# A change to a kernel

A Trainium2 kernel in raw Bass. Each change is traced through the code before it is run; then its result is given, and at the end why.

## The inputs

From the reference program:

~~~python
kernel_name = 'mk_macaron_d2_jaxref_r8_f82ae6'
~~~

The reference program's inputs, by name, type and shape:

~~~text
L0_attn_x: float32 [8, 512, 128]
L0_attn_q_w1: float32 [128, 128]
L0_attn_q_b1: float32 [128]
L0_attn_q_w2: float32 [128, 128]
L0_attn_q_b2: float32 [128]
L0_attn_k_w1: float32 [128, 128]
L0_attn_k_b1: float32 [128]
L0_attn_k_w2: float32 [128, 128]
L0_attn_k_b2: float32 [128]
L0_attn_v_w: float32 [128, 128]
L0_attn_v_b: float32 [128]
L0_attn_g_w: float32 [128, 128]
L0_attn_g_b: float32 [128]
L0_attn_p_w: float32 [128, 128]
L0_attn_p_b: float32 [128]
L0_ffn_gate_w: float32 [128, 24]
L0_ffn_gate_b: float32 [24]
L0_ffn_w1: float32 [24, 128, 512]
L0_ffn_b1: float32 [24, 512]
L0_ffn_w2: float32 [24, 512, 128]
L0_ffn_b2: float32 [24, 128]
L1_attn_wq: float32 [128, 128]
L1_attn_wk: float32 [128, 128]
L1_attn_wv: float32 [128, 128]
L1_ffn_router_w: float32 [128, 8]
L1_ffn_router_b: float32 [8]
L1_ffn_sw1: float32 [128, 256]
L1_ffn_sb1: float32 [256]
L1_ffn_sw2: float32 [256, 128]
L1_ffn_sb2: float32 [128]
L1_ffn_rw1: float32 [8, 128, 256]
L1_ffn_rb1: float32 [8, 256]
L1_ffn_rw2: float32 [8, 256, 128]
L1_ffn_rb2: float32 [8, 128]
~~~

## The kernel

This version passes the check below. Parts that the changes do not touch are left out, as marked.

~~~python
from collections import defaultdict, namedtuple
from contextlib import ExitStack
import concourse.bass as bass
import numpy as np
from concourse import mybir
F32 = mybir.dt.float32
F16 = mybir.dt.float16
I32 = mybir.dt.int32
ALU = mybir.AluOpType
ACT = mybir.ActivationFunctionType
AX = mybir.AxisListType
VECTOR, SYNC = mybir.EngineType.DVE, mybir.EngineType.SP
P = 128
D = 128
BATCHES, SEQ = 8, 512
STREAMS = 2
SB = BATCHES // STREAMS
BT = SEQ // P
NT = SB * BT
# ... lines 20 to 26 stand in the diff
HEAD_SCALE = HEAD_DIM ** -0.5
ATTN_SCALE = D ** -0.5
# ... lines 29 to 34 stand in the diff
        self.name, self.E, self.H, self.teams = name, experts, hidden, teams
        self.chunks = hidden // P
# ... lines 37 to 39 left out
        self.tiles = -(-bound // BT) * BT
# ... lines 41 to 47 stand in the diff
        return range(team * self.members, (team + 1) * self.members)
    def rows(self, team):
        return range(team * self.groups, (team + 1) * self.groups)
L0 = Layer("l0", 24, 512, 1)
L1 = Layer("l1", 8, 256, 2)
MAX_TILES = max(l.tiles * l.teams for l in (L0, L1))
assert L1.tiles <= L0.tiles and L0.teams == 1
LAYER = [L0, L0, L1, L1]
ROUNDS = len(LAYER)
MATS = ["q1", "k1", "v", "g", "q2", "k2", "p", "wq", "wq_swap", "wk", "wk_swap", "wv"]
def columns(widths):
    at, out = 0, {}
    for name, n in widths:
        out[name] = (at, at + n)
        at += n
# ... lines 63 to 74 stand in the diff
PE, SC, VE, GP, SY, DMA = "TensorE", "ScalarE", "VectorE", "GpSimd", "SyncE", "DMA"
# ... lines 76 to 78 left out
RAW_BUFFERS = 8
# ... lines 80 to 87 left out
W1_PARTS = [Ev("w1_0", 0, 0, e) for e in range(L0.E)] + [Ev("w1_1", 0, 0, u) for u in range(L1.E // L1.unit)]
# ... lines 89 to 95 stand in the diff
    return [(SY, 0.45, 0.0), (DMA, kib / 250, 2.0)]
def work(ev):
    layer = LAYER[min(ev.p, ROUNDS - 1)]
    n = layer.E * layer.nt / 1000
    unit = layer.unit
# ... lines 101 to 110 stand in the diff
        "r_soft": [[(VE, 0.6, 0.1), (SC, 1.6, 0.1)]], "r_norm": [[(VE, 0.7, 0.1)]],
# ... lines 112 to 114 left out
        "scatter": [[(GP, 1.27 * TOP_K * layer.nt, 2.2)]], "gather": [[(GP, 1.27 * TOP_K * BT, 2.4)]], "add": [[(VE, 2.4, 0.1)]],
# ... lines 116 to 122 stand in the diff
        "la_mix": [[(PE, 1.1, 0.2), (VE, 1.6, 0.1), (SY, 0.45, 0.0), (DMA, 1.5, 2.0)]], "la_moved": [[(SY, 0.45, 0.0), (DMA, 1.5, 2.0)]],
# ... lines 124 to 133 left out
        self.at, self.before, self.landings = {}, {}, {None: 0}
# ... lines 135 to 138 left out
    def take(self, user, landings=1):
        self.at[user], self.before[user] = self.free.pop(0)
        self.landings[user] = self.landings[self.before[user]] + landings
    def give(self, user):
        self.free.append((self.at[user], user))
# ... lines 144 to 147 left out
    def __init__(self, steps, rank, parent=None):
        self.steps, self.rank, self.parent, self.children = steps, rank, parent, 0
Sleep = namedtuple("Sleep", "time")
Take = namedtuple("Take", "pool users landings")
Await = namedtuple("Await", "keys")
Join = namedtuple("Join", "courses")
Run = namedtuple("Run", "ev hooks")
class Plan:
# ... lines 156 to 159 left out
        self.late_sets, self.raw = Pool(0), Pool(RAW_BUFFERS)
        self.turned, self.second, self.blocks, self.hid, self.y = Pool(4), Pool(5), Pool(5), Pool(3), Pool(2)
        self.tensor = Pool(1)
        self.now, self.count, self.events, self.done, self.waiting, self.kept = 0.0, 0, [], set(), [], STREAMS
        for rank, steps in [((-1,), self.prepare())] + [((s,), self.stream(s)) for s in range(STREAMS)]:
# ... lines 165 to 174 left out
    def spawn(self, steps, rank, parent=None):
        process = Process(steps, rank, parent)
        self.at(self.now, lambda: self.advance(process))
# ... lines 178 to 211 left out
    def give(self, pool, user):
        pool.give(user)
        self.serve(pool)
# ... lines 215 to 217 left out
    def mark(self, key):
        self.done.add(key)
        self.look()
# ... lines 221 to 250 left out
        _, _, length, ev, ended = first
# ... lines 252 to 258 left out
    def stage(self, kind, s, p, i, hooks=None):
        ev, hooks = Ev(kind, s, p, i), dict(hooks or {})
        n, reader = BANKS.get(kind, (0, None))
        users = [(ev, j) for j in range(n)]
        if n:
            yield Take(self.banks, users, 1)
        if reader:
            more = hooks.get(reader)
            def read():
                for user in users:
                    self.give(self.banks, user)
                if more:
                    more()
            hooks[reader] = read
        yield Run(ev, hooks)
    def prepare(self):
        def load(kind, s=0, i=0):
            yield from self.stage(kind, s, 0, i)
            self.mark((kind, s, i))
        def part(n):
# ... lines 279 to 287 stand in the diff
            self.spawn(load("load_x", 0, b), rank)
        for kind in ("load_const", "load_weights", "load_half", "zero"):
# ... lines 290 to 294 left out
        yield Sleep(9.0)
# ... lines 296 to 306 stand in the diff
            yield from load("zero", 1, i)
            yield Sleep(self.now + ZERO_PACE)
# ... lines 309 to 313 left out
    def normed(self, role, s, p, b):
        norm, turn = Ev("norm_" + role, s, p, b), Ev("turn_" + role, s, p, b)
# ... lines 316 to 337 left out
        layer, turn = LAYER[p], Ev("turn_g", s, p, b)
# ... lines 339 to 353 left out
        for user in users:
# ... lines 355 to 357 left out
        user = Ev("set", s, p, b)
# ... lines 359 to 377 left out
        yield Join([self.stage(kind, s, p, b, read) for kind in ("ca_q", "ca_k", "ca_v")])
        for kind in ("ca_score", "ca_flip", "ca_out"):
# ... lines 380 to 396 left out
        layer, user = LAYER[p], Ev("set", s, p, SB)
        turn = lambda kind, hooks=None: self.stage(kind, s, p, team, hooks)
# ... lines 399 to 427 left out
        layer = LAYER[p]
        per_group = BT // layer.unit
        units = range(team * layer.units, (team + 1) * layer.units)
        rank, turn = (2 * p + s, 3, team), Ev("experts", s, p, team)
# ... lines 432 to 480 left out
        for unit in units:
# ... lines 482 to 497 left out
        yield Join([self.team(s, p, team) for team in range(LAYER[p].teams)])
# ... lines 499 to 511 left out
        yield Join([self.batch(s, p, b) for b in LAYER[min(p, ROUNDS - 1)].batches(team)])
# ... lines 513 to 523 left out
    def __init__(self, sem, order, raises, s=None):
        self.sem, self.value, self.raises = sem, {}, raises
        total = 0
        for ev in order:
# ... lines 528 to 530 left out
    def after(self, ev, j=None):
        n = self.raises[ev.kind] if j is None else j + 1
        return self, self.value[ev] + n
    def after_all(self, evs):
        return self, max(self.after(ev)[1] for ev in evs)
class Lane:
    def __init__(self, engine):
        self.do, self.passed = engine, {}
    def wait_ge(self, signal, value):
        if self.passed.get(signal, 0) < value:
            self.passed[signal] = value
            self.do.wait_ge(signal.sem, value)
class Landing:
    def __init__(self, sem, pool):
        self.sem, self.pool = sem, pool
    def after(self, user):
        return self, 16 * self.pool.landings[user]
def spans(n):
    return [slice(P * i, P * i + P) for i in range(n)]
def tiles(ap, n=BT):
# ... lines 551 to 557 stand in the diff
        def sb(name, shape, dt):
            return ctx.enter_context(nc.sbuf_tensor(name, shape, dt))
        def bank(name, shape=(P, SEQ), dt=F32):
            return ctx.enter_context(nc.psum_tensor(name, list(shape), dt))
        def slots(name, n, shape=(SEQ,), dt=F32):
            mem = sb(name, [P, n, *shape], dt)
            return [mem[:, i] for i in range(n)]
        x_res = [sb(f"x_res{s}", [P, NT, D], F32) for s in range(STREAMS)]
# ... lines 566 to 572 stand in the diff
        share = [sb(f"share{s}", [P, TOP_K, NT], F32) for s in range(STREAMS)]
        tile_expert = [sb(f"tile_expert{s}", [1, 2, MAX_TILES], I32) for s in range(STREAMS)]
# ... lines 575 to 589 stand in the diff
        route_wide = slots("route_wide", STREAMS * L1.teams, (4 * L1.E * L1.nt + L1.E // 2,))
# ... lines 591 to 594 left out
        rows_dram = [[nc.dram_tensor(f"rows{s}_{n}", [(L1.tiles if n else L0.tiles) * P, 2 * D], F16, kind="Internal").ap()
                      for n in range(L1.teams)] for s in range(STREAMS)]
        y_dram = {layer: [[nc.dram_tensor(f"y_{layer.name}{s}_{n}", [layer.tiles * P, D], F32, kind="Internal").ap()
                           for n in range(layer.teams)] for s in range(STREAMS)] for layer in (L0, L1)}
# ... lines 599 to 606 stand in the diff
            return half[:, HCOL[name][0]:HCOL[name][1]]
        def block_of(layer, e):
            return block_parts(blocks[layer][:, e * layer.block:(e + 1) * layer.block], layer.H)
# ... lines 610 to 613 left out
        def bank_of(ev, j=0):
            return banks[plan.banks.at[ev, j]]
# ... lines 616 to 620 left out
        def xn_of(role, ev):
            return xn_mem[plan.xn.at[Ev("norm_" + role, *ev[1:])]]
        def xt_of(role, ev):
            return xt_mem[plan.xt.at[Ev("turn_" + role, *ev[1:])]]
        def halves(rows):
            return rows.bitcast(F16).rearrange("p (t h d) -> p t h d", t=BT, h=2)
        def raw_of(ev):
            return plan.raw.at[Ev("w1" + ev.kind[5:], *ev[1:])]
# ... lines 629 to 645 left out
        def signal(name, engine, s=None, **raises):
            return Signal(ctx.enter_context(nc.semaphore(name)), plan.order[engine], raises, s)
# ... lines 648 to 651 left out
        class Loaded:
# ... lines 653 to 659 stand in the diff
        rows_zeroed = [[Loaded(f"rows_zeroed{s}_{n}") for n in range(L1.teams)] for s in range(STREAMS)]
# ... lines 661 to 681 left out
        rows_high = signals("rows_high", SC, turn_g=1)
# ... lines 683 to 688 left out
        w1_high = signal("w1_high", SC, split_0=1, split_1=L1.unit)
# ... lines 690 to 692 left out
        rows_low = signals("rows_low", VE, turn_g=1)
# ... lines 694 to 700 stand in the diff
        counted = signals("counted", VE, r_rank=1)
# ... lines 702 to 717 left out
        zero_made = signal("zero_made", GP, zeros=1)
        def split_of(ev):
            return Ev("split" + ev.kind[2:], *ev[1:])
        w1_splits = [split_of(ev) for ev in W1_PARTS]
        def bank_read(ev, j):
# ... lines 723 to 728 stand in the diff
                return shared_gelu[s].after(ev, j)
# ... lines 730 to 776 left out
        def before_set(lane, ev, b):
            pool, user = plan.sets_for(ev.p), Ev("set", ev.s, ev.p, b)
# ... lines 779 to 784 stand in the diff
                        lane.wait_ge(zeroed, zero_landings(s, n))
# ... lines 786 to 799 left out
        def tensor_program():
            t = Lane(nc.tensor)
            def bank_free(ev, j=0):
                old = plan.banks.before[ev, j]
                if old:
                    t.wait_ge(*bank_read(*old))
            def turn(ev, role):
                xn, bk = xn_of(role, ev), bank_of(ev)
                t.wait_ge(*norm_done[ev.s].after(Ev("norm_" + role, *ev[1:])))
                t.wait_ge(const_loaded, 16)
                bank_free(ev)
# ... lines 811 to 816 stand in the diff
                t.wait_ge(*xt_done[ev.s].after(Ev("turn_g", *ev[1:])))
                t.wait_ge(weights_loaded, 16)
# ... lines 819 to 822 left out
            def shared1(ev):
                xt = xt_of("g", ev)
                t.wait_ge(*xt_done[ev.s].after(Ev("turn_g", *ev[1:])))
                t.wait_ge(weights_loaded, 16)
# ... lines 827 to 855 left out
                t.do.matmul(bk[0:1, 0:P], ej, ccol("ident"), start=True, stop=True).then_inc(tiles_named[ev.s].sem, 1)
# ... lines 857 to 934 left out
            def layer1(ev):
                layer = LAYER[ev.p]
                H, C = layer.H, layer.chunks
                first = ev.i * layer.unit
                rows, bring = Ev("fetch", ev.s, ev.p, first // BT), Ev("bring", *ev[1:])
                X = turned_mem[plan.turned.at[rows]].bitcast(F16).rearrange("p (h t n) -> p t h n", t=BT, h=2)
                blk, hb = expert_block[plan.blocks.at[bring]], bank_of(ev)
                t.wait_ge(*fetch_landed[plan.turned.at[rows]].after(rows))
                t.wait_ge(*block_copied[ev.s].after(bring))
# ... lines 944 to 950 stand in the diff
                        t.do.matmul(out, high[:, at], xl, start=False, stop=False)
                        m = t.do.matmul(out, low[:, at], xh, start=False, stop=True)
                m.then_inc(hidden_made[ev.s].sem, 1)
            def layer2(ev):
                layer = LAYER[ev.p]
                H, C = layer.H, layer.chunks
                first = ev.i * layer.unit
                l1, bring, group = Ev("l1", *ev[1:]), Ev("bring", *ev[1:]), Ev("out", ev.s, ev.p, first // BT)
                blk, second = expert_block[plan.blocks.at[bring]], second_mem[plan.second.at[bring]]
                hid, ob = hid_mem[plan.hid.at[l1]], bank_of(group)
                t.wait_ge(*hidden_gelu[ev.s].after(l1))
                t.wait_ge(*second_landed[plan.second.at[bring]].after(bring))
                t.wait_ge(*bias_split.after(Ev("bias", 0, 0, 0)))
                bank_free(group)
                for j in range(layer.unit):
                    out = ob[:, D * ((first + j) % BT):D * ((first + j) % BT) + D]
                    select = block_parts(blk[:, j * layer.block:(j + 1) * layer.block], H)[2]
                    t.do.matmul(out, select, bcol("b2_0" if layer is L0 else "b2_1"), start=True, stop=False)
                    for c in range(C):
                        at = slice(j * H + c * P, j * H + c * P + P)
                        m = t.do.matmul(out, hid[:, at], second[:, at], start=False, stop=(c == C - 1))
# ... lines 972 to 978 stand in the diff
# ... lines 979 to 1014 left out
        def scalar_program():
            a = Lane(nc.scalar)
            def copy_turned(ev, role):
# ... lines 1018 to 1022 left out
                a.do.activation(xt, bank_of(ev)[:, :], ACT.Copy).then_inc(xt_done[ev.s].sem, 1)
# ... lines 1024 to 1031 stand in the diff
                    a.wait_ge(*attn_made[ev.s].after(Ev("ca_out", *ev[1:])))
# ... lines 1033 to 1051 left out
            def linear_soft(ev):
# ... lines 1053 to 1057 left out
                for j, mag in enumerate(mags):
                    a.wait_ge(*attn_exp[ev.s].after(ev, j))
                    a.do.activation(mag, mag, ACT.Ln, bias=ccol("one")).then_inc(attn_exp[ev.s].sem, 1)
            def causal_v(ev):
                before_set(a, ev, ev.i)
                a.wait_ge(*attn_made[ev.s].after(ev))
                a.do.activation(set_of(ev, ev.i)[0][4], bank_of(ev)[:, :], ACT.Copy).then_inc(attn_copy[ev.s].sem, 1)
            def causal_exp(ev):
                mem, small = set_of(ev, ev.i)
                a.wait_ge(*score_topped[ev.s].after(ev))
                for i, at, col in SCORE_TILES:
                    probs, _ = score_parts(mem, i)
                    e = a.do.activation(probs, bank_of(ev, at)[:, col:col + P * i + P], ACT.Exp, bias=small[:, BT + i:BT + i + 1],
                                        scale=ATTN_SCALE, accum_out=small[:, 2 * BT + i:2 * BT + i + 1])
                    e.then_inc(attn_exp[ev.s].sem, 1)
            def causal_flip(ev):
                mem, _ = set_of(ev, ev.i)
                for i, at, col in SCORE_TILES:
                    _, flipped = score_parts(mem, i)
                    a.wait_ge(*attn_made[ev.s].after(ev, last_in_bank(at)))
# ... lines 1078 to 1102 stand in the diff
                ob = bank_of(Ev("out", *ev[1:]))
                a.wait_ge(*expert_out[ev.s].after(Ev("l2", ev.s, ev.p, (ev.i + 1) * BT // layer.unit - 1)))
# ... lines 1105 to 1107 left out
                a.do.activation(y_mem[plan.y.at[ev]], ob[:, :], ACT.Copy).then_inc(y_copied[ev.s].sem, 1)
# ... lines 1109 to 1139 left out
        def vector_program():
            v = Lane(nc.vector)
            steps = [0]
            def then(m):
                m.then_inc(step.sem, 1)
                steps[0] += 1
                v.wait_ge(step, steps[0])
            def x_current(ev):
                old = x_written(ev)
                if old is None:
                    v.wait_ge(x_loaded[ev.s][ev.i], 16)
# ... lines 1151 to 1181 stand in the diff
                stats, mean_var, rstd, var, sq = sm[:, 0:24], sm[:, 24:32], sm[:, 32:36], sm[:, 36:40], sm[:, 40:44]
# ... lines 1183 to 1189 left out
                for i in range(BT):
# ... lines 1191 to 1202 stand in the diff
                elif old:
                    turn = Ev("turn_" + old.kind[-1], *old[1:])
                    v.wait_ge(*turned[old.s].after(turn))
                    if turn.kind == "turn_g":
                        v.wait_ge(*rows_high[old.s].after(turn))
                        v.wait_ge(*rows_low[old.s].after(turn))
# ... lines 1209 to 1212 left out
            def low_rows(ev):
# ... lines 1214 to 1220 stand in the diff
                E = layer.E
# ... lines 1222 to 1249 left out
            def route_top(ev):
                layer, (team, k) = LAYER[ev.p], divmod(ev.i, TOP_K)
                E = layer.E
# ... lines 1253 to 1270 left out
            def route_rank(ev):
                E = LAYER[ev.p].E
# ... lines 1273 to 1279 left out
            def route_slot(ev):
                layer = LAYER[ev.p]
                E = layer.E
# ... lines 1283 to 1292 left out
                then(v.do.tensor_tensor_scan(end, hcol("ones")[:, 0:E], need, 0.0, ALU.mult, ALU.add))
# ... lines 1294 to 1307 left out
            def route_end(ev):
                layer = LAYER[ev.p]
                E = layer.E
# ... lines 1311 to 1356 left out
            def bring_block(ev, place):
# ... lines 1358 to 1364 stand in the diff
                    v.wait_ge(*expert_out[old.s].after(Ev("l2", *old[1:])))
# ... lines 1366 to 1431 left out
            def causal_top(ev):
# ... lines 1433 to 1442 left out
                v.do.tensor_scalar(neg, top, -ATTN_SCALE, None, ALU.mult).then_inc(score_topped[ev.s].sem, 1)
# ... lines 1444 to 1457 left out
            for ev in plan.order[VE]:
# ... lines 1459 to 1466 stand in the diff
                    norm(ev)
# ... lines 1468 to 1514 left out
                    causal_out(ev)
# ... lines 1516 to 1524 stand in the diff
                if ev.p == 0 or ev.i > 0 and ev.p == LAYER.index(L1):
# ... lines 1526 to 1530 left out
                for b in LAYER[ev.p].batches(ev.i):
                    rows = rows_mem[SB * s + b].bitcast(F16)
# ... lines 1533 to 1563 left out
        def sync_program():
            y = Lane(nc.sync)
            def load(ev):
                layer = (L0, L1)[ev.i % 2]
                if ev.kind == "load_x":
                    x = x_res[ev.s][:, BT * ev.i:BT * ev.i + BT, :]
                    y.do.dma_start(x, x_view(x_in, ev.s, ev.i)).then_inc(x_loaded[ev.s][ev.i].sem, 16)
                elif ev.kind == "load_const":
                    y.do.dma_start(const[:, :], const_in).then_inc(const_loaded.sem, 16)
                elif ev.kind == "load_weights":
                    y.do.dma_start(weights[:, :], w_in).then_inc(weights_loaded.sem, 16)
# ... lines 1575 to 1593 stand in the diff
                n, groups = zeroed_groups(ev)
                y.wait_ge(*zero_made.after(Ev("zeros", 0, 0, 0)))
                dst = rows_dram[ev.s][n][groups[0] * SEQ:(groups[-1] + 1) * SEQ].rearrange("(n p a) c -> p n (a c)", p=P, a=BT)
                src = zeros.bitcast(F16).unsqueeze(1).to_broadcast([P, len(groups), BT * 2 * D])
                y.do.dma_start(dst, src).then_inc(rows_zeroed[ev.s][n].sem, 16)
# ... lines 1599 to 1631 left out
            def store_y(ev):
# ... lines 1633 to 1641 left out
                y.do.dma_start(dst, tiles(y_mem[slot])).then_inc(y_stored[slot].sem, 16)
# ... lines 1643 to 1656 left out
            for ev in plan.order[SY]:
# ... lines 1658 to 1665 stand in the diff
                    load_w1(ev, L1, w1_1)
# ... lines 1667 to 1688 left out
def constants():
# ... lines 1690 to 1704 left out
    put("rev1", (L1.E - np.arange(L1.E)).astype(f)[None, :])
# ... lines 1706 to 1718 stand in the diff
    from concourse.bass_utils import run_bass_kernel_spmd
    a = {k: np.asarray(v) for k, v in inputs.items()}
    swap = np.arange(D) ^ 1
    turn = np.arange(D).reshape(HEADS, HEAD_DIM).T.ravel()
# ... lines 1723 to 1729 left out
    for name, m in (("gate_w0", a["L0_ffn_gate_w"]), ("gate_w1", a["L1_ffn_router_w"]),
# ... lines 1731 to 1748 stand in the diff
    args.append(nc.dram_tensor("out_0_dram", (BATCHES, SEQ, D), F32, kind="ExternalOutput").ap())
# ... lines 1750 to 1752 left out
~~~

## The check

Each version is built for the chip and then run in the instruction-level simulator with its race detector on. The run must end, and the outputs must be finite and agree with the reference within bounds. A version can fail by a data race, a semaphore race, a deadlock, NaN or inf, wrong values, a read of memory that it has not written, or a refusal by the build. The simulator fills memory that was never written with NaN and refuses most reads of bytes that still belong to an earlier tile.

## Change 1, to the kernel above

~~~diff
--- before.py
+++ after.py
@@ -20,7 +20,6 @@
 TOP_K = 2
 EPS = 1e-5
 RSQRT_GUESS = 0x5F3759DF
-NEWTON_STEPS = 3
 SIGN_BIT = -0x80000000
 HEADS = 16
 HEAD_DIM = D // HEADS
@@ -29,6 +28,7 @@
 X_SCALE = 32.0
 W_SCALE = 32.0
 SEL_VALUE = 4.0
+LAST = D - 1
 LOW_ROW = 32
 class Layer:
     def __init__(self, name, experts, hidden, teams):
@@ -41,7 +41,7 @@
         self.unit = SEQ // hidden
         self.units = self.tiles // self.unit
         self.groups = self.tiles // BT
-        self.block = hidden + P // 2 + self.chunks
+        self.block = hidden + P // 2
     def team(self, b):
         return b // self.members
     def batches(self, team):
@@ -63,12 +63,14 @@
     return out, at
 WCOL, WCOLS = columns([(m, D) for m in MATS] + [
     ("gate_w0", L0.E), ("gate_w1", L1.E), ("gate_b0", L0.E), ("gate_b1", L1.E),
-    ("sw1", L1.H), ("sw2", L1.chunks * D), ("q_b1", 1), ("k_b1", 1), ("v_b", 1), ("g_b", 1), ("sb1", L1.chunks),
-    ("b1_0", L0.E * L0.chunks), ("b1_1", L1.E * L1.chunks)])
-BCOL, BCOLS = columns([("b2_0", D), ("b2_1", D), ("q_b2", D), ("k_b2", D), ("p_b", D), ("sb2", D)])
+    ("sw1", L1.H), ("sw2", L1.chunks * D), ("q_b1", 1), ("k_b1", 1), ("v_b", 1), ("g_b", 1), ("sb1", L1.chunks)])
+BCOL, BCOLS = columns([("b2_0", D), ("b2_1", D), ("q_b2", D), ("k_b2", D), ("p_b", D), ("sb2", D),
+                       ("w1_last0", L0.H), ("w1_last1", L1.H)])
+BIAS_KEPT = BCOL["w1_last0"][0]
+BIAS_PIECES = [(lo, min(lo + SEQ, end)) for start, end in ((0, BIAS_KEPT), (BIAS_KEPT, BCOLS)) for lo in range(start, end, SEQ)]
 CCOL, CCOLS = columns([("ident", P), ("heads", D), ("causal", P), ("cos", SEQ), ("sin", SEQ),
                        ("carry0", L0.E * L0.nt), ("carry1", L1.E * L1.nt), ("rev0", L0.E), ("rev1", L1.E), ("iota", 1), ("one", 1)])
-HCOL, HCOLS = columns([("ident", P), ("before", P), ("ones", P), ("select", L0.E * P)])
+HCOL, HCOLS = columns([("before", P), ("ones", P), ("select", L0.E * P), ("select_cut", L0.E * P)])
 HALF_KEPT = HCOL["select"][0]
 LATE_SETS, LATE_ROWS = 4, 1
 Ev = namedtuple("Ev", "kind s p i")
@@ -89,7 +91,7 @@
 def last_in_bank(at):
     return max(n for n, tile in enumerate(SCORE_TILES) if tile[1] == at)
 BANKS = {"turn_a": (1, SC), "turn_g": (1, SC), "score": (1, VE), "shared1": (2, SC), "shared2": (1, VE), "r_rank": (1, None),
-         "r_end": (1, None), "l1": (1, SC), "la_qk": (2, SC), "la_vg": (2, SC), "la_second": (2, None), "la_heads": (1, VE),
+         "r_end": (1, None), "l1": (1, SC), "split_0": (1, VE), "split_1": (1, VE), "la_qk": (2, SC), "la_vg": (2, SC), "la_second": (2, None), "la_heads": (1, VE),
          "la_mix": (2, VE), "la_out": (1, VE), "ca_q": (2, VE), "ca_k": (2, VE), "ca_v": (1, SC), "ca_score": (SCORE_BANKS, SC),
          "ca_flip": (SCORE_BANKS, SC), "ca_out": (1, VE)}
 def copied(kib):
@@ -101,10 +103,11 @@
     fixed = {
         "load_x": [copied(310)], "load_const": [copied(930)], "load_weights": [copied(1140)], "load_half": [copied(200)],
         "load_select": [copied(1500)],
-        "bias": [copied(400) + [(VE, 4.0, 0.1)]], "b1": [[(VE, 0.4, 0.1)]],
-        "w1_0": [copied(220)], "w1_1": [copied(220)], "split_0": [[(SC, 0.6, 0.1), (VE, 0.7, 0.1)]], "split_1": [[(SC, 0.7, 0.1), (VE, 0.8, 0.1)]],
+        "load_bias": [copied(800)], "load_cut": [copied(800)], "bias": [[(VE, 6.5, 0.1)]],
+        "w1_0": [copied(220)], "w1_1": [copied(220)], "split_0": [[(PE, 1.15, 0.2), (SC, 0.6, 0.1), (VE, 0.7, 0.1)]],
+        "split_1": [[(PE, 1.2, 0.2), (SC, 0.7, 0.1), (VE, 0.8, 0.1)]],
         "zeros": [[(GP, 0.5, 0.1)]], "zero": ev.kind == "zero" and [copied(290 * len(zeroed_groups(ev)[1]))],
-        "norm_a": [[(VE, 4.5, 0.1)]], "norm_g": [[(VE, 4.5, 0.1)]],
+        "norm_a": [[(VE, 4.0, 0.1)]], "norm_g": [[(VE, 4.0, 0.1)]],
         "turn_a": [[(PE, 0.5, 0.2), (SC, 0.55, 0.15)]], "turn_g": [[(PE, 0.5, 0.2), (SC, 1.1, 0.15), (VE, 0.7, 0.1)]],
         "score": [[(PE, 0.55, 0.2), (VE, 0.2, 0.1)]],
         "shared1": [[(PE, 1.85, 0.2), (SC, 1.3, 0.15)]], "shared2": [[(PE, 2.1, 0.2), (VE, 0.7, 0.1)]],
@@ -116,7 +119,7 @@
         "regs": [[(VE, 1.2, 0.1)], [(SY, 1.2, 0.1)]],
         "bring": [[(VE, 0.47 if unit == 1 else 0.6, 0.1)], [(SY, 0.45 * unit + 0.08, 0.0), (DMA, 1.1, 2.0)]],
         "fetch": [[(SY, 1.3, 0.0), (DMA, 1.1, 2.0)]],
-        "l1": [[(PE, 0.75, 0.22), (SC, 1.08, 0.16)]], "l2": [[(PE, 1.04 if unit == 1 else 1.09, 0.22)]], "ystore": [[(SC, 0.55, 0.15)] + copied(256)],
+        "l1": [[(PE, 0.75, 0.22), (SC, 0.62, 0.16)]], "l2": [[(PE, 1.04 if unit == 1 else 1.09, 0.22)]], "ystore": [[(SC, 0.55, 0.15)] + copied(256)],
         "la_qk": [[(PE, 1.85, 0.2), (SC, 1.3, 0.15)]], "la_vg": [[(PE, 1.85, 0.2), (SC, 1.3, 0.15)]],
         "la_second": [[(PE, 2.4, 0.2), (VE, 1.4, 0.1)]], "la_soft": [[(SC, 5.0, 0.15), (VE, 1.4, 0.1)]],
         "la_heads": [[(PE, 1.0, 0.2), (VE, 0.2, 0.1)]],
@@ -279,9 +282,8 @@
             ev = W1_PARTS[n]
             yield Take(self.raw, [ev], 1)
             yield from self.stage(*ev)
-            yield Await([("scatter", 0, 0)])
-            yield from self.stage("split" + ev.kind[2:], 0, 0, ev.i)
-            self.give(self.raw, ev)
+            yield Await(["bias"])
+            yield from self.stage("split" + ev.kind[2:], 0, 0, ev.i, {PE: lambda: self.give(self.raw, ev)})
         rank = (-1,)
         self.spawn(self.stage("zeros", 0, 0, 0), rank)
         for b in range(SB):
@@ -296,11 +298,11 @@
         for b in range(SB):
             self.spawn(load("load_x", 1, b), rank)
         yield Sleep(15.0)
-        self.spawn(load("load_select"), rank)
-        yield Await([("scatter", 0, 0)])
-        yield Sleep(self.now + 2.0)
-        self.spawn(load("bias"), (0, 1))
-        self.spawn(self.stage("b1", 0, 0, 0), (0, 1))
+        for kind in ("load_bias", "load_cut", "load_select"):
+            self.spawn(load(kind), rank)
+        yield Await([("scatter", 0, 0), ("load_bias", 0, 0), ("load_cut", 0, 0)])
+        yield from self.stage("bias", 0, 0, 0)
+        self.mark("bias")
         yield Join(parts[RAW_BUFFERS:])
         self.mark("split")
         for i in range(len(ZERO_PARTS[1])):
@@ -551,7 +553,7 @@
     return ap.rearrange("p (t c) -> p t c", t=n)
 def block_parts(words, hidden):
     v = words.bitcast(F16)
-    return v[:, 0:hidden], v[:, hidden:2 * hidden], v[:, 2 * hidden:2 * hidden + P], words[:, hidden + P // 2:]
+    return v[:, 0:hidden], v[:, hidden:2 * hidden], v[:, 2 * hidden:2 * hidden + P]
 def macaron_program(nc, x_in, w_in, bias_in, const_in, half_in, w1_0, w2_0, w1_1, w2_1, x_out):
     with ExitStack() as ctx:
         plan = Plan()
@@ -566,7 +568,7 @@
         weights = sb("weights", [P, WCOLS], F32)
         const = sb("const", [P, CCOLS], F32)
         half = sb("half", [P, HALF_KEPT], F16)
-        bias = sb("bias", [P, BCOLS], F16)
+        bias = sb("bias", [P, BIAS_KEPT], F16)
         blocks = {layer: sb(f"blocks_{layer.name}", [P, layer.E * layer.block], F32) for layer in (L0, L1)}
         expert_block = slots("expert_block", plan.blocks.n, (max(l.block * l.unit for l in (L0, L1)),))
         slot_index = [sb(f"slot_index{s}", [P, TOP_K, NT], I32) for s in range(STREAMS)]
@@ -575,15 +577,20 @@
         xn_mem, xt_mem = slots("xn", 2), slots("xt", 2)
         set_mem = slots("set", EARLY_SETS, (EARLY_BUFFERS, SEQ))
         zeros = set_mem[-1][:, 0]
+        startup = set_mem[1].rearrange("p n c -> p (n c)").bitcast(F16)
+        select_cut, w1_last = startup[:, 0:L0.E * P], startup[:, L0.E * P:L0.E * P + BCOLS - BIAS_KEPT]
         late = blocks[L0][:, 0:(6 * LATE_SETS + 2 * LATE_ROWS) * SEQ].rearrange("p (n c) -> p n c", c=SEQ)
         late_set_mem = [late[:, 6 * i:6 * i + 6] for i in range(LATE_SETS)]
         xn_mem += [late[:, 6 * LATE_SETS + i] for i in range(LATE_ROWS)]
         xt_mem += [late[:, 6 * LATE_SETS + LATE_ROWS + i] for i in range(LATE_ROWS)]
-        rows_mem = slots("rows_sent", STREAMS * SB)
+        rows_sent = sb("rows_sent", [P, STREAMS * SB, SEQ], F32)
+        rows_mem = [rows_sent[:, i] for i in range(STREAMS * SB)]
         score_mem = slots("scores", STREAMS, (L0.E * NT,))
         got_mem = slots("got", plan.got.n)
         turned_mem = slots("turned", plan.turned.n)
-        second_mem, hid_mem, y_mem = slots("second", plan.second.n), slots("hid", plan.hid.n), slots("y", plan.y.n)
+        second_mem, hid_mem = slots("second", plan.second.n), slots("hid", plan.hid.n)
+        y_pair = sb("y", [P, plan.y.n * SEQ], F32)
+        y_mem = [y_pair[:, i * SEQ:(i + 1) * SEQ] for i in range(plan.y.n)]
         raw_mem = hid_mem + second_mem
         norm_mem = slots("norm", 2, (48,))
         route_small = {L0: slots("route_l0", STREAMS, (2, 96)), L1: slots("route_l1", STREAMS * L1.teams, (2, 40))}
@@ -599,8 +606,10 @@
         heads_dram = [nc.dram_tensor(f"heads{i}", [HEADS, D, SEQ // HEADS], F32, kind="Internal").ap() for i in range(BATCHES)]
         def wcol(name):
             return weights[:, WCOL[name][0]:WCOL[name][1]]
+        def bias_part(lo, hi):
+            return bias[:, lo:hi] if lo < BIAS_KEPT else w1_last[:, lo - BIAS_KEPT:hi - BIAS_KEPT]
         def bcol(name):
-            return bias[:, BCOL[name][0]:BCOL[name][1]]
+            return bias_part(*BCOL[name])
         def ccol(name):
             return const[:, CCOL[name][0]:CCOL[name][1]]
         def hcol(name):
@@ -653,7 +662,7 @@
             def __init__(self, name):
                 self.sem = ctx.enter_context(nc.semaphore(name))
         x_loaded = [[Loaded(f"x_loaded{s}_{b}") for b in range(SB)] for s in range(STREAMS)]
-        const_loaded, weights_loaded, half_loaded, bias_loaded = (Loaded(n + "_loaded") for n in ("const", "weights", "half", "bias"))
+        const_loaded, weights_loaded, half_loaded, bias_loaded, cut_loaded = (Loaded(n + "_loaded") for n in ("const", "weights", "half", "bias", "cut"))
         HALF_DONE = 2 * 16
         select_loaded = {layer: Loaded(f"select_loaded_{layer.name}") for layer in (L0, L1)}
         raw_loaded = landing("raw_loaded", plan.raw)
@@ -694,7 +703,7 @@
         scores_done = signals("scores_done", VE, score=1)
         x_done = signals("x_done", VE, shared2=1, add=2, la_out=1, ca_out=1)
         bias_split = signal("bias_split", VE, bias=1)
-        b1_placed = signal("b1_placed", VE, b1=2)
+        w1_part = signal("w1_part", PE, split_0=1, split_1=1)
         w1_low = signal("w1_low", VE, split_0=1, split_1=L1.unit)
         exp_asked = signals("exp_asked", VE, r_soft=1)
         gap_made = signals("gap_made", VE, r_gap=1)
@@ -723,6 +732,8 @@
             s, kind = ev.s, ev.kind
             if kind in ("turn_a", "turn_g"):
                 return xt_done[s].after(ev)
+            if kind in ("split_0", "split_1"):
+                return w1_low.after(ev)
             if kind == "score":
                 return scores_done[s].after(ev)
             if kind == "shared1":
@@ -779,6 +790,8 @@
             old = pool.before[user]
             if old:
                 lane.wait_ge(*set_read(old))
+            elif pool.at[user] == 1:
+                lane.wait_ge(*w1_low.after_all(w1_splits))
             elif pool.at[user] == EARLY_SETS - 1:
                 for s, teams in enumerate(rows_zeroed):
                     for n, zeroed in enumerate(teams):
@@ -811,6 +824,19 @@
                 for at in spans(BT):
                     m = t.do.transpose(bk[:, at], xn[:, at], ccol("ident"))
                 m.then_inc(turned[ev.s].sem, 1)
+            def cut_last(ev, layer):
+                part = Ev("w1" + ev.kind[5:], *ev[1:])
+                bk, raw, last = bank_of(ev), raw_mem[plan.raw.at[part]], bcol("w1_last0" if layer is L0 else "w1_last1")
+                t.wait_ge(const_loaded, 16)
+                t.wait_ge(cut_loaded, 16)
+                t.wait_ge(*bias_split.after(Ev("bias", 0, 0, 0)))
+                t.wait_ge(*raw_loaded[plan.raw.at[part]].after(part))
+                bank_free(ev)
+                for i in range(layer.unit):
+                    e, at = ev.i * layer.unit + i, slice(i * layer.H, (i + 1) * layer.H)
+                    t.do.matmul(bk[:, at], ccol("ident"), raw[:, at], start=True, stop=False)
+                    m = t.do.matmul(bk[:, at], select_cut[:, P * e:P * e + P], last, start=False, stop=True)
+                m.then_inc(w1_part.sem, 1)
             def score(ev):
                 layer = LAYER[ev.p]
                 xt, bk, E = xt_of("g", ev), bank_of(ev), layer.E
@@ -944,7 +970,7 @@
                 bank_free(ev)
                 for j in range(layer.unit):
                     xh, xl = X[:, (first + j) % BT, 0, :], X[:, (first + j) % BT, 1, :]
-                    high, low, _, _ = block_parts(blk[:, j * layer.block:(j + 1) * layer.block], H)
+                    high, low, _ = block_parts(blk[:, j * layer.block:(j + 1) * layer.block], H)
                     for c, at in enumerate(spans(C)):
                         out = hb[:, j * H + c * P:j * H + c * P + P]
                         t.do.matmul(out, high[:, at], xh, start=True, stop=False)
@@ -972,7 +998,9 @@
                 m.then_inc(expert_out[ev.s].sem, 1)
             for ev in plan.order[PE]:
                 kind = ev.kind if ev else None
-                if kind in ("turn_a", "turn_g"):
+                if kind in ("split_0", "split_1"):
+                    cut_last(ev, L0 if kind == "split_0" else L1)
+                elif kind in ("turn_a", "turn_g"):
                     turn(ev, kind[-1])
                 elif kind == "score":
                     score(ev)
@@ -1024,8 +1052,8 @@
             def high_rows(ev):
                 if ev.p > 0:
                     a.wait_ge(scattered[ev.s][ev.i], SCATTERS * ev.p)
-                high = halves(rows_mem[SB * ev.s + ev.i])[:, :, 0, :]
-                a.do.activation(high, tiles(xn_of("g", ev)), ACT.Copy, scale=X_SCALE).then_inc(rows_high[ev.s].sem, 1)
+                high = halves(rows_mem[SB * ev.s + ev.i])[:, :, 0, 0:LAST]
+                a.do.activation(high, tiles(xn_of("g", ev))[:, :, 0:LAST], ACT.Copy, scale=X_SCALE).then_inc(rows_high[ev.s].sem, 1)
             def shared1(ev):
                 before_set(a, ev, ev.i)
                 if ev.p == 3:
@@ -1078,25 +1106,18 @@
                     m = a.do.activation(flipped, bank_of(ev, at)[:, col:col + P * i + P], ACT.Copy)
                     m.then_inc(attn_copy[ev.s].sem, 1)
             def split_w1(ev, layer):
-                raw = raw_mem[raw_of(ev)]
-                a.wait_ge(*raw_loaded[raw_of(ev)].after(Ev("w1" + ev.kind[5:], *ev[1:])))
+                bk = bank_of(ev)
+                a.wait_ge(*w1_part.after(ev))
                 for i in range(layer.unit):
                     high = block_of(layer, ev.i * layer.unit + i)[0]
-                    a.do.activation(high, raw[:, i * layer.H:(i + 1) * layer.H], ACT.Copy, scale=W_SCALE).then_inc(w1_high.sem, 1)
+                    a.do.activation(high, bk[:, i * layer.H:(i + 1) * layer.H], ACT.Copy, scale=W_SCALE).then_inc(w1_high.sem, 1)
             def hidden(ev):
-                layer = LAYER[ev.p]
-                H, C = layer.H, layer.chunks
-                blk = expert_block[plan.blocks.at[Ev("bring", *ev[1:])]]
                 hid, hb = hid_mem[plan.hid.at[ev]], bank_of(ev)
                 a.wait_ge(*hidden_made[ev.s].after(ev))
                 old = plan.hid.before[ev]
                 if old:
                     a.wait_ge(*expert_out[old.s].after(Ev("l2", *old[1:])))
-                for j in range(layer.unit):
-                    b1 = block_parts(blk[:, j * layer.block:(j + 1) * layer.block], H)[3]
-                    for c in range(C):
-                        at = slice(j * H + c * P, j * H + c * P + P)
-                        m = a.do.activation(hid[:, at], hb[:, at], ACT.Gelu, bias=b1[:, c:c + 1], scale=1 / (X_SCALE * W_SCALE))
+                m = a.do.activation(hid, hb[:, :], ACT.Gelu, scale=1 / (X_SCALE * W_SCALE))
                 m.then_inc(hidden_gelu[ev.s].sem, 1)
             def copy_y(ev):
                 layer = LAYER[ev.p]
@@ -1151,31 +1172,25 @@
                 else:
                     v.wait_ge(*x_done[ev.s].after(old))
             def split_biases(ev):
-                raw, high = turned_mem, y_mem[1].bitcast(F16)
+                raw, high = turned_mem, y_pair.bitcast(F16)
                 v.do.memset(bias[:, :], 0.0)
-                v.wait_ge(bias_loaded, 32)
-                pieces = [(lo, min(lo + SEQ, BCOLS)) for lo in range(0, BCOLS, SEQ)]
-                for lo, hi in pieces:
-                    m = v.do.tensor_scalar(high[:, lo:hi], raw[lo // SEQ][:, 0:hi - lo], 1 / SEL_VALUE, None, ALU.mult)
+                v.do.memset(w1_last, 0.0)
+                v.wait_ge(bias_loaded, 16 * len(BIAS_PIECES))
+                for r, (lo, hi) in enumerate(BIAS_PIECES):
+                    m = v.do.tensor_scalar(high[:, lo:hi], raw[r][:, 0:hi - lo], 1 / SEL_VALUE, None, ALU.mult)
                 then(m)
                 low = slice(LOW_ROW, 2 * LOW_ROW)
-                for lo, hi in pieces:
-                    v.do.tensor_copy(bias[0:LOW_ROW, lo:hi], high[0:LOW_ROW, lo:hi])
-                    m = v.do.scalar_tensor_tensor(bias[low, lo:hi], raw[lo // SEQ][low, 0:hi - lo], 1 / SEL_VALUE, high[low, lo:hi],
-                                                  ALU.mult, ALU.subtract)
+                for r, (lo, hi) in enumerate(BIAS_PIECES):
+                    part = bias_part(lo, hi)
+                    v.do.tensor_copy(part[0:LOW_ROW], high[0:LOW_ROW, lo:hi])
+                    m = v.do.scalar_tensor_tensor(part[low], raw[r][low, 0:hi - lo], 1 / SEL_VALUE, high[low, lo:hi], ALU.mult, ALU.subtract)
                 m.then_inc(bias_split.sem, 1)
-            def place_b1(ev):
-                v.wait_ge(weights_loaded, 16)
-                for layer, name in ((L0, "b1_0"), (L1, "b1_1")):
-                    dst = blocks[layer][:, :].rearrange("p (e c) -> p e c", e=layer.E)[:, :, layer.block - layer.chunks:layer.block]
-                    v.do.tensor_copy(dst, wcol(name).rearrange("p (e c) -> p e c", e=layer.E)).then_inc(b1_placed.sem, 1)
             def split_w1(ev, layer):
-                raw = raw_mem[raw_of(ev)]
-                v.wait_ge(*raw_loaded[raw_of(ev)].after(Ev("w1" + ev.kind[5:], *ev[1:])))
+                bk = bank_of(ev)
                 for i in range(layer.unit):
-                    high, low, _, _ = block_of(layer, ev.i * layer.unit + i)
+                    high, low, _ = block_of(layer, ev.i * layer.unit + i)
                     v.wait_ge(*w1_high.after(ev, i))
-                    m = v.do.scalar_tensor_tensor(low, raw[:, i * layer.H:(i + 1) * layer.H], W_SCALE, high, ALU.mult, ALU.subtract)
+                    m = v.do.scalar_tensor_tensor(low, bk[:, i * layer.H:(i + 1) * layer.H], W_SCALE, high, ALU.mult, ALU.subtract)
                     m.then_inc(w1_low.sem, 1)
             def norm(ev):
                 sm, xn, x = norm_mem[plan.norms.at[ev]], xn_mem[plan.xn.at[ev]], x_res[ev.s]
@@ -1191,12 +1206,14 @@
                     m = v.do.bn_aggr(mean_var[:, 2 * i:2 * i + 2], stats[:, 6 * i:6 * i + 6])
                 then(m)
                 then(v.do.tensor_scalar(var, mean_var.rearrange("p (t v) -> p t v", v=2)[:, :, 1], EPS, None, ALU.add))
-                then(v.do.tensor_scalar(rstd.bitcast(I32), var.bitcast(I32), 1, None, ALU.logical_shift_right))
-                then(v.do.tensor_scalar(rstd.bitcast(I32), rstd.bitcast(I32), -1.0, float(RSQRT_GUESS), ALU.mult, ALU.add))
-                for _ in range(NEWTON_STEPS):
-                    then(v.do.tensor_tensor(sq, rstd, rstd, ALU.mult))
-                    then(v.do.scalar_tensor_tensor(sq, sq, -0.5, var, ALU.mult, ALU.mult))
-                    then(v.do.scalar_tensor_tensor(rstd, sq, 1.5, rstd, ALU.add, ALU.mult))
+                then(v.do.tensor_scalar(rstd.bitcast(I32), var.bitcast(I32), -0.5, float(RSQRT_GUESS), ALU.mult, ALU.add))
+                then(v.do.tensor_tensor(sq, rstd, rstd, ALU.mult))
+                then(v.do.tensor_tensor(sq, sq, var, ALU.mult))
+                then(v.do.scalar_tensor_tensor(sq, sq, -10 / 3, sq, ALU.add, ALU.mult))
+                then(v.do.scalar_tensor_tensor(rstd, sq, 5.0, rstd, ALU.add, ALU.mult))
+                then(v.do.tensor_tensor(sq, rstd, rstd, ALU.mult))
+                then(v.do.scalar_tensor_tensor(sq, sq, -0.5 * (3 / 8) ** 3, var, ALU.mult, ALU.mult))
+                then(v.do.scalar_tensor_tensor(rstd, sq, 1.5 * 3 / 8, rstd, ALU.add, ALU.mult))
                 old = plan.xn.before[ev]
                 if old and old.kind == "bring":
                     v.wait_ge(*block_copied[old.s].after(old))
@@ -1214,7 +1231,8 @@
                 rows = halves(rows_mem[SB * ev.s + ev.i])
                 v.wait_ge(*norm_done[ev.s].after(Ev("norm_g", *ev[1:])))
                 v.wait_ge(*rows_high[ev.s].after(ev))
-                m = v.do.scalar_tensor_tensor(rows[:, :, 1, :], tiles(xn_of("g", ev)), X_SCALE, rows[:, :, 0, :], ALU.mult, ALU.subtract)
+                high, low = rows[:, :, 0, 0:LAST], rows[:, :, 1, 0:LAST]
+                m = v.do.scalar_tensor_tensor(low, tiles(xn_of("g", ev))[:, :, 0:LAST], X_SCALE, high, ALU.mult, ALU.subtract)
                 m.then_inc(rows_low[ev.s].sem, 1)
             def score(ev):
                 layer = LAYER[ev.p]
@@ -1358,7 +1376,6 @@
                 layer = LAYER[ev.p]
                 blk = expert_block[plan.blocks.at[ev]]
                 v.wait_ge(*w1_low.after_all(w1_splits))
-                v.wait_ge(*b1_placed.after(Ev("b1", 0, 0, 0)))
                 v.wait_ge(select_loaded[layer], 16)
                 old = plan.blocks.before[ev]
                 if old:
@@ -1459,8 +1476,6 @@
                 kind = ev.kind if ev else None
                 if kind == "bias":
                     split_biases(ev)
-                elif kind == "b1":
-                    place_b1(ev)
                 elif kind in ("split_0", "split_1"):
                     split_w1(ev, L0 if kind == "split_0" else L1)
                 elif kind in ("norm_a", "norm_g"):
@@ -1516,9 +1531,13 @@
         def gpsimd_program():
             g = Lane(nc.gpsimd)
             def zero(ev):
+                last = rows_sent.bitcast(F16).rearrange("p n (t h d) -> p (n t) h d", t=BT, h=2)[:, :, :, LAST]
+                g.do.memset(last[:, :, 0], X_SCALE)
+                g.do.memset(last[:, :, 1], 0.0)
                 g.do.memset(zeros, 0.0).then_inc(zero_made.sem, 1)
             def scatter(ev):
                 s, sent = ev.s, [Ev("turn_g", ev.s, ev.p, b) for b in LAYER[ev.p].batches(ev.i)]
+                g.wait_ge(*zero_made.after(Ev("zeros", 0, 0, 0)))
                 g.wait_ge(*rows_high[s].after_all(sent))
                 g.wait_ge(*rows_low[s].after_all(sent))
                 g.wait_ge(*slots_ready[s].after(Ev("r_slot", *ev[1:])))
@@ -1575,19 +1594,21 @@
                 elif ev.kind == "load_half":
                     y.do.dma_start(half[:, :], half_in[:, 0:HALF_KEPT]).then_inc(half_loaded.sem, 16)
                     y.do.dma_start(first_select, half_in[:, HALF_KEPT:HALF_KEPT + P]).then_inc(half_loaded.sem, 16)
+                elif ev.kind == "load_cut":
+                    lo, hi = HCOL["select_cut"]
+                    y.do.dma_start(select_cut, half_in[:, lo:hi]).then_inc(cut_loaded.sem, 16)
+                elif ev.kind == "load_bias":
+                    for r, (lo, hi) in enumerate(BIAS_PIECES):
+                        y.do.dma_start(turned_mem[r][:, 0:hi - lo], bias_in[:, lo:hi]).then_inc(bias_loaded.sem, 16)
                 elif ev.kind == "load_select":
                     dst = blocks[layer][:, :].bitcast(F16).rearrange("p (e c) -> p e c", e=layer.E)[:, :, 2 * layer.H:2 * layer.H + P]
                     src = half_in[:, HALF_KEPT:HALF_KEPT + layer.E * P].rearrange("p (e c) -> p e c", c=P)
                     y.do.dma_start(dst, src).then_inc(select_loaded[layer].sem, 16)
-            def load_biases(ev):
-                for r, lo in enumerate(range(0, BCOLS, SEQ)):
-                    hi = min(lo + SEQ, BCOLS)
-                    y.do.dma_start(turned_mem[r][:, 0:hi - lo], bias_in[:, lo:hi]).then_inc(bias_loaded.sem, 16)
             def load_w1(ev, layer, source):
                 raw, n = plan.raw.at[ev], layer.unit
                 old = plan.raw.before[ev]
                 if old:
-                    y.wait_ge(*w1_low.after(split_of(old)))
+                    y.wait_ge(*w1_part.after(split_of(old)))
                 src = source[ev.i * n:ev.i * n + n].rearrange("e d h -> d e h")
                 y.do.dma_start(raw_mem[raw].rearrange("p (e h) -> p e h", e=n), src).then_inc(raw_loaded[raw].sem, 16)
             def zero_rows(ev):
@@ -1658,8 +1679,6 @@
                 kind = ev.kind if ev else None
                 if kind and kind.startswith("load_"):
                     load(ev)
-                elif kind == "bias":
-                    load_biases(ev)
                 elif kind == "w1_0":
                     load_w1(ev, L0, w1_0)
                 elif kind == "w1_1":
@@ -1706,13 +1725,15 @@
     put("iota", r[:, None])
     put("one", 1)
     h = np.zeros((P, HCOLS), np.float16)
-    h[:, HCOL["ident"][0]:HCOL["ident"][1]] = np.eye(P)
     h[:, HCOL["before"][0]:HCOL["before"][1]] = r[:, None] < r[None, :]
     h[:, HCOL["ones"][0]:HCOL["ones"][1]] = 1
     sel = np.zeros((P, L0.E, P), np.float16)
     for e in range(L0.E):
         sel[e, e, :] = sel[LOW_ROW + e, e, :] = SEL_VALUE
     h[:, HCOL["select"][0]:HCOL["select"][1]] = sel.reshape(P, -1)
+    cut = -sel
+    cut[:, :, LAST] = 0
+    h[:, HCOL["select_cut"][0]:HCOL["select_cut"][1]] = cut.reshape(P, -1)
     return c, h
 def kernel(**inputs):
     import concourse.bacc as bacc
@@ -1731,18 +1752,17 @@
                     ("gate_b0", a["L0_ffn_gate_b"][None, :]), ("gate_b1", a["L1_ffn_router_b"][None, :]), ("sw1", a["L1_ffn_sw1"]),
                     ("sw2", a["L1_ffn_sw2"].reshape(L1.chunks, P, D).transpose(1, 0, 2).reshape(P, -1)),
                     ("q_b1", a["L0_attn_q_b1"][:, None]), ("k_b1", a["L0_attn_k_b1"][:, None]), ("v_b", a["L0_attn_v_b"][turn][:, None]),
-                    ("g_b", a["L0_attn_g_b"][turn][:, None]), ("sb1", a["L1_ffn_sb1"].reshape(L1.chunks, P).T),
-                    ("b1_0", a["L0_ffn_b1"].reshape(-1, P).T), ("b1_1", a["L1_ffn_rb1"].reshape(-1, P).T)):
+                    ("g_b", a["L0_attn_g_b"][turn][:, None]), ("sb1", a["L1_ffn_sb1"].reshape(L1.chunks, P).T)):
         w[:, WCOL[name][0]:WCOL[name][1]] = m
     rows = np.zeros((P, BCOLS), np.float32)
     for name, m in (("b2_0", a["L0_ffn_b2"]), ("b2_1", a["L1_ffn_rb2"]),
                     ("q_b2", a["L0_attn_q_b2"][turn][None, :]), ("k_b2", a["L0_attn_k_b2"][turn][None, :]), ("p_b", a["L0_attn_p_b"][None, :]),
-                    ("sb2", a["L1_ffn_sb2"][None, :])):
+                    ("sb2", a["L1_ffn_sb2"][None, :]), ("w1_last0", a["L0_ffn_w1"][:, LAST]), ("w1_last1", a["L1_ffn_rw1"][:, LAST])):
         for at in (0, LOW_ROW):
             rows[at:at + m.shape[0], BCOL[name][0]:BCOL[name][1]] = m
     c, h = constants()
-    arrays = {"x": a["L0_attn_x"], "w": w, "bias_rows": rows, "const": c, "half": h, "w1_0": a["L0_ffn_w1"], "w2_0": a["L0_ffn_w2"],
-              "w1_1": a["L1_ffn_rw1"], "w2_1": a["L1_ffn_rw2"]}
+    arrays = {"x": a["L0_attn_x"], "w": w, "bias_rows": rows, "const": c, "half": h, "w1_0": np.concatenate([a["L0_ffn_w1"][:, :LAST], a["L0_ffn_b1"][:, None]], axis=1), "w2_0": a["L0_ffn_w2"],
+              "w1_1": np.concatenate([a["L1_ffn_rw1"][:, :LAST], a["L1_ffn_rb1"][:, None]], axis=1), "w2_1": a["L1_ffn_rw2"]}
     arrays = {f"in_{k}_dram": np.ascontiguousarray(v) for k, v in arrays.items()}
     nc = bacc.Bacc("TRN2", target_bir_lowering=False, num_devices=1)
     args = [nc.dram_tensor(k, v.shape, mybir.dt.from_np(v.dtype), kind="ExternalInput").ap() for k, v in arrays.items()]
~~~

### Trace

1. Hunks in order.
   - `NEWTON_STEPS` goes and `LAST = 127` arrives. `block` loses `chunks`.
   - The b1 columns leave `weights`. `bias_in` gains `w1_last0` and `w1_last1`, with `BIAS_KEPT` and `BIAS_PIECES`. In `half_in`, "ident" goes and "select_cut" arrives.
   - BANKS gives `split_0` and `split_1` one bank each, released at VE. The costs and the `prepare` order change: splits await "bias", and raw is given back at the PE hook.
   - `select_cut` and `w1_last` alias `set_mem[1]`. `rows_sent` and `y_pair` now name the whole tensors, from which `rows_mem` and `y_mem` are sliced.
   - Semaphores: `cut_loaded` and `w1_part` are new, `b1_placed` goes.
   - `before_set` gains a wait for slot 1. `cut_last` runs on PE; `split_w1` reads PSUM.
   - `high_rows` and `low_rows` leave column 127. GpSimd presets that column, and `scatter` waits on `zero_made`.
   - `hidden` becomes one activation. `norm` has a new iteration. The host data follows.

2. Algebra of the fold. A normalised row sums to zero, so x[127] = -sum of the others, and W'[d] = W[d] - W[127] for d < 127. Row 127 of the sent row is `X_SCALE`, that is x = 1, and host row 127 of w1 is b1. `cut[:, :, LAST] = 0` keeps b1 uncut. In `cut_last`, identity times raw gives W, then `select_cut` adds -4 * (high + low), where high + low is a quarter of W[127]. Expert e = 23 uses rows 23 and 55, both below 64. The low row stays 0 for column 127. Scale: 32 * 32 cancels against `1 / (X_SCALE * W_SCALE)`, so the result is x·W' + b1. Padding rows that still hold the start-up zeros now give gelu(0), and nothing printed gathers them.

3. Does the identity need the norm to have no gain? The raw w1 was already used unmodified after `norm`, and no gamma column exists in `WCOL`. So the sum is zero up to rounding.

4. The norm iteration. The seed is `bits * -0.5 + guess`, the same as shift and subtract to fp32 rounding. With w = y²·var, `(sq - 10/3) * sq` and `(+5) * rstd` give y(w² - 10w/3 + 5), which is 8/3 of the cubic step 15/8 - 10w/8 + 3w²/8. The last lines carry (3/8)³ and 1.5 * 3/8, which cancel the 8/3. A seed error of 3.4% makes w - 1 about 0.07. The cubic step leaves about 1e-4 and Newton about 2e-8. Every operation goes through `then`, so the same-engine hazards are covered.

5. Bias pieces. `BIAS_KEPT` = 6 * 128 = 768 and `BCOLS` = 768 + 512 + 256 = 1536. The pieces are 0-512, 512-768, 768-1280 and 1280-1536. Four pieces fit `Pool(4)` for turned, and the wait of 64 equals 4 * 16, the full total. The staging needs 1536 fp16 of `y_pair`'s 2048. No piece straddles 768, so `bias_part` is well defined. The low operands all start at partition 32, so the quadrants agree. Rows 64 and up are zero by the two memsets, hence no NaN in K = 128.

6. PSUM in `cut_last`. L0 uses 512 columns; L1 uses two groups at 0-256 and 256-512. The second `start=True` clears the bank's bits only after the first group has ended, which the Trainium skill's PSUM page describes as clearing bits, not data. ScalarE reads after `w1_part`. VectorE reads after `w1_high` per expert, so ScalarE has left that half for i = 0. For L1, does ScalarE read i = 1 while VectorE reads i = 0? ScalarE issues both activations back to back, while VectorE starts i = 0 after the first `w1_high`. Both would be reads of one bank, and that page says that read with read on one bank and quadrant can collide. The same pattern stands in passing code: `hidden`-style banks are single-reader, but `la_soft` and the others are out of sight. Whether the simulator's detector treats two reads as a conflict is not stated. A race detector normally needs a writer, so this stays a small risk.

7. Bank reuse: `bank_read` returns `w1_low.after(ev)`, raised once for L0 and twice for L1, after both readers. Raw reuse: `w1_part.after(split_of(old))` follows PE's last read of raw, and no other engine reads raw now. That closes.

8. Removed waits. `b1_placed` guarded columns that no longer exist, and its `weights_loaded` wait covered only that copy. The raw wait on ScalarE and VectorE is replaced through `w1_part`. `blocks[L0]` has 24 * 576 = 13824 words, and `late` needs 26 * 512 = 13312. Whether any hidden line uses `hcol("ident")` is not visible; the printed transposes use `ccol("ident")`.

9. Column 127 of the rows. GpSimd writes it once, ScalarE and VectorE write only 0:127, and the scatter waits on `zero_made`, raised by the third memset on the same queue. Each Q7 core runs its own share in order, and the semaphore needs all eight. The element sets are disjoint, so ScalarE needs no order with the memset. Later rounds never rewrite the column.

10. `y_pair` first use: `copy_y` waits on `expert_out`, whose `layer2` waited on `bias_split`. That signal is on the last operation reading the staging. The first fetch into turned slots 2 and 3 has its wait in lines left out.

11. Startup alias. It needs 3072 + 768 = 3840 fp16. `set_mem[1]` has `EARLY_BUFFERS` = 4 buffers, or 4096 fp16. Does a first user of set slot 1 come before the splits? It would wait on `w1_low.after_all(w1_splits)`, raised by VectorE's own later program, and would hang. Splits need scatter (0, 0). Set users in the print are the attention, the shared FFN (L1 only) and `Ev("set", s, p, SB)` in routing. If L0 routing takes a set in round 0, stream 1 might take slot 1 early. The take in lines 380 to 427 and `EARLY_SETS` are left out. The added wait names slot 1 specifically, beside the older one for the last slot, but it is no proof of order.

12. `hidden`: `hb[:, :]` is 512 wide, equal to unit * H for both layers, and `hid` is 512. That is the same mapping as the old spans.

13. Operand forms: `rows_sent.bitcast` and `y_pair.bitcast` are called on the tensor itself; nothing printed refuses it. SBUF use falls slightly.

14. Weighing. The arithmetic, counts and visible waits all close. The riskiest new access is the use of `set_mem[1]` for startup data, closed for data order by `lane.wait_ge(*w1_low.after_all(w1_splits))`. That line leaves a possible hang if stream 1's round 0 routing takes slot 1. After it comes the two-reader bank in L1's split. No printed line shows either failing, so the forecast is a pass with deadlock as the main alternative.

Verdict before the run: it passes the check (chance of passing: 64 in 100).

### Result

The version failed with a data race.

~~~text
PsumBankConflict: PSUM bank conflict (core 0): DVE READ(bank2) and the earlier Activation READ(bank2) both use PSUM bank 2, partitions 0-31, and nothing orders them: the earlier instruction is Activation instruction #31 and engine DVE is only synchronized with Activation instructions through #30.
Prior Instruction I-12307 : ACT Activation out=[dt.float16@blocks_l1_set+640:[[5120, 128], [1, 256]]] in=[dt.float32@bank2_set+256:[[512, 128], [1, 256]], 0, 32, 0] func=ActivationFunctionType.Copy  update:S[w1_high]++1
Current Instruction I-14182 : DVE TensorScalarPtr wait:S[w1_high]>=21 out=[dt.float16@blocks_l1_set+256:[[5120, 128], [1, 256]]] in=[dt.float32@bank2_set:[[512, 128], [1, 256]], 32, dt.float16@blocks_l1_set:[[5120, 128], [1, 256]]] op0=AluOpType.mult reverse0=False op1=AluOpType.subtract reverse1=False apply_transpose=False is_tensor_scalar_addr=False is_scalar_tensor_tensor=True is_tensor_tensor_scan=False negate_second_output=False  update:S[w1_low]++1
~~~

## Trying a fix

Step 6 found this. ScalarE's #31 reads `bank2_set+256` for i = 1, while VectorE reads `bank2_set` for i = 0 after `w1_high` >= 21, which covers only #30. `w1_high.after(ev, i)` must become the event's full count before VectorE reads the bank.

~~~diff
--- before.py
+++ after.py
@@ -1190,5 +1190,5 @@
                 for i in range(layer.unit):
                     high, low, _ = block_of(layer, ev.i * layer.unit + i)
-                    v.wait_ge(*w1_high.after(ev, i))
+                    v.wait_ge(*w1_high.after(ev))
                     m = v.do.scalar_tensor_tensor(low, bk[:, i * layer.H:(i + 1) * layer.H], W_SCALE, high, ALU.mult, ALU.subtract)
                     m.then_inc(w1_low.sem, 1)
~~~

`after(ev)` adds `L1.unit` = 2 for `split_1`, so VectorE's first read follows both ScalarE reads; for `split_0` the count stays 1. ScalarE waits only on `w1_part` here, so no cycle arises, and `bank_read` still waits for the last `w1_low`. The remaining risk is a fault hidden behind this one: the order of set slot 1 against the splits, or accuracy of the fold. A pass is more likely. Chance of passing: 77 in 100.

The patched version deadlocked.

~~~text
DeadlockException: Deadlock detected!
simulate(): machine quiescent with 5 timeline(s) still parked — deadlock:
  Core 0: DVE waits for an instruction of its own.
  Core 0: DVE is stuck at I-14214 (EventSemaphore, just before kernel.py:1384): w1_low (Sem208) is 29 and must be >= 32. DVE I-14241 (TensorScalarPtr, kernel.py:1193) would add 1, but comes 11 instructions after this wait, on the same engine; 2 more instructions would add to it.
  Core 0: ACT is stuck at I-12326 (EventSemaphore, just before kernel.py:1051): turned1 (Sem160) is 0 and must be >= 1. PE I-4119 (Matmult, kernel.py:825) would add 1, but comes 4 instructions after I-4115, where PE is stuck; 23 more instructions would add to it.
[cut]
~~~

### A second try, on top of the first

The bank conflict is gone; a fault it hid shows. `after_all(w1_splits)` is 24 + 8 = 32. Line 1384 falls just past `bring_block`'s printed lines, whose wait needs 32; VectorE has raised 29, and the three missing raises, line 1193 in `split_w1`, follow on its own queue. The earlier message's `w1_high` >= 21 at L1's expert 0 shows only 20 of 24 L0 splits ahead of it. `self.mark("split")` follows `Join(parts[RAW_BUFFERS:])`, which omits the first eight, all L0, so likely three of those lag behind a bring. The change likely exposed this by moving `self.give(self.raw, ev)` to the `PE` hook: a buffer returning no longer proves a finished split. The repair marks each part after its stage and awaits all of them before `split`.

~~~diff
--- before.py
+++ after.py
@@ -285,4 +285,5 @@
             yield Await(["bias"])
             yield from self.stage("split" + ev.kind[2:], 0, 0, ev.i, {PE: lambda: self.give(self.raw, ev)})
+            self.mark(("split", n))
         rank = (-1,)
         self.spawn(self.stage("zeros", 0, 0, 0), rank)
@@ -305,4 +306,5 @@
         self.mark("bias")
         yield Join(parts[RAW_BUFFERS:])
+        yield Await([("split", n) for n in range(len(W1_PARTS))])
         self.mark("split")
         for i in range(len(ZERO_PARTS[1])):
~~~

The plan now marks `split` only after all 28 parts, so work that awaits it follows the 32nd `w1_low` raise on VectorE. All parts await only `bias`, which precedes this wait, so the plan itself should not stall. That a bring awaits `split` rests on left-out lines. The shifted order may also meet the slot 1 wait too early, or uncover a numerical fault; a pass remains more likely than not. Chance of passing: 70 in 100.

The patched version passed the check.

The run confirms that the two edits together pass; the first alone deadlocked, the second was not run alone, and no chip ran them. The patch cures both faults. VectorE's expert 0 no longer overlaps ScalarE's expert 1. For the joined parts the new `Await` likely repeats the `Join`. The second try guessed at left-out lines about brings and `parts`. "All parts await only `bias`" is false: they also execute `yield Take(self.raw, [ev], 1)` and take a bank. "shows only 20 of 24 L0 splits" holds as at most 20.

## Why change 1 failed

Two rules decide. The first stands in the message and in the Trainium skill's PSUM page: accesses of two engines collide per bank and 32-partition quadrant, reads against reads and disjoint columns included. Before the change both engines' `split_w1` read `raw_mem[raw_of(ev)]` in SBUF, where the per-expert wait covered the only dependency between the two engines, on `high`.

The second concerns the deadlock. VectorE's queue is in order, so a wait that only later VectorE instructions can satisfy never ends. `w1_low.after_all(w1_splits)` is safe in `bring_block` only when the plan puts every split's VectorE part ahead of the first bring. Before the change, `self.give(self.raw, ev)` followed the whole split stage, so each returned buffer stood for a finished split. The plan's `split` mark likely leaned on that; the link from the mark to the brings is in left-out lines.

A chip can be harmed by the first fault: that page reports `PSUM_COLLISION` and mostly wrong data for overlapping ScalarE and VectorE reads. The deadlocked order could not finish there either.

The trace in hindsight. Step 6 found the exact pair and then let it go with "A race detector normally needs a writer, so this stays a small risk." It had just cited the rule that two reads collide, and the check names races without excluding that case. It also said "The same pattern stands in passing code" while naming only single-reader banks. Step 14 then said that no printed line shows a failure, which step 6 contradicts.

Step 11 asked the right question of the wrong wait. A VectorE wait for all of `w1_low`, met by VectorE's own later program, did hang, but in `bring_block` and not on set slot 1. Step 1 had noted that raw is given back at the `PE` hook, and step 7 checked that only for reuse of the buffer. It did not ask what else the later return had guaranteed, with `Join(parts[RAW_BUFFERS:])` printed beside it.

The patched version keeps the slot 1 wait and ran to the end. Its plan also holds `split` back longer, so that run does not show that the failing version's order was free of a hang there.

To carry over. When a change moves an operand shared by two engines from SBUF into PSUM, recheck every per-piece wait by bank and quadrant: no access of one engine may be left unordered against an access of the other to the same bank and quadrant, even if both only read and the columns differ. Where the first engine issues its accesses there back to back, the second must wait for the last of them. When it also returns a buffer earlier, look for every place that took the return as proof that the whole stage was finished, above all before a wait that an engine's own later instructions must satisfy.
